# A change to a kernel

A Trainium2 kernel in raw Bass. Each change is traced through the code before it is run; then its result is given, and at the end why.

## The inputs

From the reference program:

~~~python
kernel_name = 'mk_conv_preact_d2_conv_nchw256_r4_98800e'
~~~

The reference program's inputs, by name, type and shape:

~~~text
x: float32 [16, 64, 56, 56]
L0_conv_bn_gamma: float32 [64]
L0_conv_bn_beta: float32 [64]
L0_conv_bn_mean: float32 [64]
L0_conv_bn_var: float32 [64]
L0_conv_qk_w: float32 [128, 64]
L0_conv_v_w: float32 [64, 64]
L1_conv_w_out: float32 [64, 64]
L1_conv_b_out: float32 [64]
~~~

## The kernel

This version passes the check below. Parts that the changes do not touch are left out, as marked.

~~~python
from contextlib import ExitStack
import concourse.bass as bass
from concourse import mybir
F32 = mybir.dt.float32
ALU = mybir.AluOpType
ACT = mybir.ActivationFunctionType
AX_X = mybir.AxisListType.X
P = 128
B, C, H, W = 16, 64, 56, 56
HW = H * W
BP = B // 2
BANK = 512
WS = 7
NI = H // WS
S = WS * WS
SP = 64
# ... lines 17 to 19 left out
UNITS = BP * NI
VW = 48
ATT_SCALE = 16 ** -0.5
BN_EPS = 1e-6
GN_EPS = 1e-5
CHUNKS = 7
STATS_UNIT = 6
STATS_OF = [range(CHUNKS + (BP - 1) * CHUNKS * q // (4 * STATS_UNIT), CHUNKS + (BP - 1) * CHUNKS * (q + 1) // (4 * STATS_UNIT))
            for q in range(4 * STATS_UNIT)]
TV = 0
PV = 0
PEEL = STATS_UNIT + 1
PAIRS_OF_TURN = [slice(0, 1), slice(1, BP), slice(0, BP)]
KS = 5
R = 2
RG = 8
GR = H // RG
HR = GR + 2 * R
WP = W + 2 * R
HALO = HR * WP
RAW = HR * W
PIX = GR * W
LH = 8
HD = C // LH
NK = KS * KS
CH = HD // 2
TILE = CH * (GR + R) * (W + R)
HALF_PLANE = [(0, 0), (0, 1), (0, 2)] + [(dy, dx) for dy in (1, 2) for dx in range(-2, 3)]
# ... lines 48 to 50 left out
def region(dy, dx):
    rows = GR + dy
    c0 = min(R, R - dx)
    return R - dy, rows, c0, W + abs(dx)
def segments(rows, cols):
    if rows * cols <= BANK:
# ... lines 57 to 70 stand in the diff
LAST_GROUP = 2
LAST_TO = 50e3
LAST_RUN = 1
SOFT_SAME = 4
SOFT_FROM = 0.0
MARGIN = dict(dve=0.0, pool=0.0)
SOFT_RUN = 1
def tile_columns(task):
    if task[0] == "s":
        _, rows, _, cols = region(*HALF_PLANE[task[1]])
        return CH * rows * cols
    return CH * PIX
def span(eng, columns, instructions=1):
    return columns * RATES[eng][0] + instructions * RATES[eng][1]
MODEL = []
def plan(scores, values, soft_first=SOFT_STEPS, soft_last=0, norm_first=False, group=GROUP, scores_to=SCORES_TO,
         soft_run=SOFT_RUN):
    s = [("s", t, a) for t0 in range(0, S_TILES, 2) for a in range(2)
         for t in range(t0, min(t0 + 2, S_TILES))] if scores else []
    v = [list(range(NK)), list(range(NK))] if values else [[], []]
    n_s = len(s)
    free = {"dve": 0.0, "pool": 0.0, "pe": 0.0, "act": 0.0}
    used_up = {"dve": [], "pool": []}
    flying = []
    unsummed = [NK, NK]
    unscored = [2] * S_TILES
    copied = {}
    steps = []
    norms = [(1e3, (2, 1))] if norm_first else []
    softs = [(SOFT_FROM, (1, m)) for m in range(soft_first, SOFT_STEPS)]
    exps = {"todo": min(SUB_PARTS, max(0, MAX_PARTS + SUB_PARTS - soft_first)), "end": 0.0, "run": 0}
    def act(ready, length, step):
        start = max(free["act"], ready)
        free["act"] = start + length
        steps.append((start, len(steps), step))
        return free["act"]
    def sum_until(time):
        while flying and min(flying)[0] <= time:
            end, who, task, columns = min(flying)
            flying.remove(min(flying))
            start = max(free["pe"], end)
            if task[0] == "s" and task[1] >= 2:
                start = max(start, copied[task[1] - 2])
            free["pe"] = start + span("pe", columns)
            used_up[who].append(free["pe"])
            steps.append((end, len(steps), (who, task)))
            if task[0] == "s":
                unscored[task[1]] -= 1
            if task[0] == "s" and not unscored[task[1]]:
                copied[task[1]] = act(free["pe"], 2 * span("act", PIX), ("copy", task[1]))
                if task[1] == S_TILES - 1:
                    softs.extend((copied[task[1]], (0, m)) for m in range(soft_last))
            if task[0] == "v":
                unsummed[task[1]] -= len(task[2])
                if not unsummed[task[1]]:
                    if task[1] == 0 or not scores:
                        norms.append((free["pe"], (1, task[1])))
                    if scores:
                        act(end, CH * span("act", RAW) + span("act", CH * PIX), ("pixels", task[1]))
    def vector_step(time, wait):
        if norms and (norms[0][0] <= time + 300 or wait):
            ready, step = norms.pop(0)
            start = max(time, ready)
            steps.append((start, len(steps), ("norm", step)))
            free["dve"] = start + span("dve", CH * PIX)
            return True
        if not softs or (exps["run"] >= soft_run and not wait):
            return False
        ready, (offset, m) = softs[0]
        if m >= MAX_PARTS + SUB_PARTS:
            ready = max(ready, exps["end"])
        if ready > time + 300 and not wait:
            return False
        softs.pop(0)
        exps["run"] += 1
        start = max(time, ready)
        steps.append((start, len(steps), ("soft", (offset, m))))
        sub = MAX_PARTS <= m < MAX_PARTS + SUB_PARTS
        free["dve"] = start + span("dve", KS * PIX if sub else 6 * PIX if m == SOFT_STEPS - 1 else NK * PIX // MAX_PARTS)
        if sub:
            exps["end"] = act(free["dve"], span("act", KS * PIX), ("exp", (offset, m - MAX_PARTS)))
            exps["todo"] -= offset
        return True
    while s or v[0] or v[1]:
        start = {}
        for w in ("dve", "pool"):
            n = len(used_up[w]) + sum(f[1] == w for f in flying)
            start[w] = free[w] if n < SLOTS[w] else \
                max(free[w], used_up[w][n - SLOTS[w]] if n - SLOTS[w] < len(used_up[w]) else float("inf"))
        who = "dve" if start["dve"] <= start["pool"] else "pool"
        time = start[who]
        if flying and min(flying)[0] <= time:
            sum_until(min(flying)[0])
            continue
        if who == "dve" and vector_step(time, False):
            continue
        half = 0 if v[0] else 1
        can_v = v[half] and exps["todo"] <= 0 and not any(n == (2, 1) for _, n in norms) and \
            (half == 0 or not (unsummed[0] or norms))
        can_s = s and (s[0][2] == 0 or time >= LATE_PIXELS or not norm_first)
        due = (n_s - len(s)) * (scores_to - SCORES_FROM) < n_s * (time - SCORES_FROM)
        if can_s and (due or not can_v):
            task = s.pop(0) + (who == "dve",)
            columns = tile_columns(task)
            length = span(who, columns)
            if who == "dve":
                columns //= 2
                length += span(who, columns)
        elif can_v:
            n = group if who == "dve" else 1
            task = ("v", half, tuple(v[half][:n]))
            v[half] = v[half][n:]
            columns = CH * PIX
            length = (2 * len(task[2]) - 1) * span(who, columns)
        else:
            if who == "dve" and not flying and vector_step(time, True):
                continue
            free[who] = time + 200
            continue
        if who == "dve":
            exps["run"] = 0
        free[who] = time + length
        flying.append((time + length + MARGIN[who], who, task, columns))
    sum_until(float("inf"))
    while vector_step(free["dve"], True):
        pass
    MODEL.append(max(free.values()))
    return [step for _, _, step in sorted(steps)]
ONLY_S = plan(True, False, soft_last=SOFT_SAME)
SECOND = plan(True, True, soft_first=SOFT_SAME, soft_last=SOFT_SAME, scores_to=SECOND_TO, soft_run=SECOND_RUN)
FULL = plan(True, True, soft_first=SOFT_SAME, soft_last=SOFT_SAME, norm_first=True)
LAST = plan(True, True, soft_first=SOFT_SAME, soft_last=SOFT_STEPS, norm_first=True, scores_to=LAST_TO,
            soft_run=LAST_RUN, group=LAST_GROUP)
ONLY_V = plan(False, True, norm_first=True, group=GROUP_LAST)
def count(steps, who):
    return sum(1 for w, _ in steps if w == who)
def copies_until(steps, t):
    copies = [task for kind, task in steps if kind == "copy"]
    return copies.index(t) + 1 if t >= 0 else 0
def links(steps):
    return sum((1 if t[0] == "s" else 2 * len(t[2]) - 2) for w, t in steps if w == "dve")
def before(j, number):
    if isinstance(j, int) and j < 2:
        return j * number(ONLY_S)
    if isinstance(j, int) and j == LH:
        return before(LH - 1, number) + number(LAST)
# ... lines 217 to 228 stand in the diff
    attn_dram = nc.dram_tensor("attn_dram", (2, C, BP, RG, PIX), F32).ap()
    x_rows = x.rearrange("(bp b2) c h w -> (b2 c) bp (h w)", b2=2)
    out_rows = out.rearrange("(bp b2) c h w -> (b2 c) bp (h w)", b2=2)
    attn_rows = attn_dram.rearrange("b2 c bp rg n -> (b2 c) bp (rg n)")
    with ExitStack() as ctx:
        def sem(name):
            return ctx.enter_context(nc.semaphore(name))
        consts = ctx.enter_context(nc.sbuf_tensor("consts", [P, 2400], F32))
        arena = ctx.enter_context(nc.sbuf_tensor("arena", [P, 50400], F32))
        PS = ctx.enter_context(nc.psum_tensor("PS", [P, 8, BANK], F32))
        used = [0, 0]
        def const(n):
            used[0] += n
            assert used[0] <= 2400
            return consts[:, used[0] - n:used[0]]
        def room(n):
            used[1] += n
            assert used[1] <= 50400, used[1]
            return arena[:, used[1] - n:used[1]]
# ... lines 248 to 250 left out
        w_nat = [const(P) for _ in range(4)]
# ... lines 252 to 256 left out
        chunk_stats = const(UNITS * 6)
# ... lines 258 to 265 left out
        row_par = const(2 * C)
        no_rows = const(R * W)
        t_scale, t_bias, t_tmp = const(BP), const(BP), const(BP)
        xs = room(BP * HW).rearrange("p (b n) -> p b n", b=BP)
        tok = [room(UT) for _ in range(2)]
        qk_sb = [[room(UT + SP) for _ in range(2)] for _ in range(2)]
        v_ch = [room(2 * 4 * SP).rearrange("p (e r s) -> p e r s", e=2, r=4) for _ in range(2)]
        k_bd = [room(2 * HEADS_R * S).rearrange("p (r h s) -> p r h s", r=2, h=HEADS_R) for _ in range(4)]
        v_bd = [[room(16 * VW).rearrange("p (g n) -> p g n", n=VW) for _ in range(2)] for _ in range(2)]
        probs = [room(HEADS_R * SP).rearrange("p (h s) -> p h s", s=SP) for _ in range(4)]
        row_max = [room(HEADS_R) for _ in range(2)]
        probs_T = [room(4 * P).rearrange("p (j n) -> p j n", j=4) for _ in range(2)]
        rden = [room(HEADS_R) for _ in range(2)]
        o_tok = [room(2 * 2 * 2 * C).rearrange("p (e u b c) -> p e u b c", b=2, e=2, u=2) for _ in range(2)]
        res = [room(UT) for _ in range(2)]
# ... lines 281 to 298 stand in the diff
        at_in = [room(HW) for _ in range(BP)]
        x_loaded = [sem(f"x_loaded{i}") for i in range(BP)]
        par_loaded = sem("par_loaded")
        w_zeroed = sem("w_zeroed")
        masks_ready = sem("masks_ready")
# ... lines 304 to 328 left out
        x1_stats = sem("x1_stats")
        res_ready = sem("res_ready")
        added = sem("added")
        pair_ready = sem("pair_ready")
        sel_done = sem("sel_done")
        row_par_ready = sem("row_par_ready")
        no_rows_ready = sem("no_rows_ready")
        edges_stored = sem("edges_stored")
        pads_zeroed = sem("pads_zeroed")
        x1_stored = sem("x1_stored")
        raw_loaded = [sem("raw_loaded0"), sem("raw_loaded1")]
        scaled = sem("scaled")
        xh_ready = sem("xh_ready")
        dprod = sem("dprod")
        dprod_used = sem("dprod_used")
        pprod = sem("pprod")
        pprod_used = sem("pprod_used")
        dlink = sem("dlink")
# ... lines 347 to 350 left out
        lden_done = sem("lden_done")
        lsum_done = sem("lsum_done")
        out_norm = sem("out_norm")
# ... lines 354 to 360 left out
        def unit_pixels(u):
            off = (u // NI) * HW + (u % NI) * W
            first = arena[:, off:off + 1] if isinstance(u, int) else arena[:, bass.ds(off, 1)]
            return bass.AP(first.tensor, first.offset, [list(first.ap[0]), [1, NI], [NI * W, WS], [NI, WS]])
        def of_pair(t, u):
            return t[:, u // NI:u // NI + 1] if isinstance(u, int) else t[:, bass.ds(u // NI, 1)]
        def residue(buf, e, r):
            return buf[:, e * ELT + r:e * ELT + r + 4 * (SP - 1) + 1:4]
        def units(eng, unit, peel=1):
            for u in range(peel):
                unit(u, u % 2, u == 0, False)
            with eng.Fori(0, (UNITS - 1 - peel) // 2) as i:
                unit(peel + 2 * i, peel % 2, False, False)
                unit(peel + 1 + 2 * i, 1 - peel % 2, False, False)
            for u in range(peel + (UNITS - 1 - peel) // 2 * 2, UNITS):
                unit(u, u % 2, False, u == UNITS - 1)
        def heads(eng, iteration, looped=LH - 4):
            iteration(0, 0, True, False, ONLY_S)
            iteration(1, 1, True, True, SECOND)
            with eng.Fori(0, looped // 2) as i:
                iteration(2 + 2 * i, 0, True, True, FULL)
                iteration(3 + 2 * i, 1, True, True, FULL)
            for j in range(2 + looped, LH):
                iteration(j, j % 2, True, True, FULL if j + 1 < LH else LAST)
            iteration(LH, 0, False, True, ONLY_V)
        def multiply(eng, task, jp, buf):
            if task[0] == "s":
                _, t, a, _ = task
                dy, dx = HALF_PLANE[t]
                r0, rows, c0, cols = region(dy, dx)
                X = xh[jp][:, a * CH:(a + 1) * CH]
                tile = buf[:, 0:CH * rows * cols].rearrange("p (c h w) -> p c h w", c=CH, h=rows)
                return [(tile, X[:, :, r0:r0 + rows, c0:c0 + cols],
                         X[:, :, r0 + dy:r0 + dy + rows, c0 + dx:c0 + dx + cols])]
            _, half, ks = task
            X = xh[1 - jp][:, half * CH:(half + 1) * CH]
            ops = []
            for m, k in enumerate(ks):
                dst = dve_extra[m % 2] if m else buf[:, 0:CH * PIX]
                dy, dx = ALL_SHIFTS[k]
                weight = sc[1 - jp][:, k, :].rearrange("p (h w) -> p h w", w=W)
                ops.append((dst.rearrange("p (c h w) -> p c h w", c=CH, h=GR),
                            X[:, :, R + dy:R + dy + GR, R + dx:R + dx + W],
                            weight.unsqueeze(1).to_broadcast([P, CH, GR, W])))
            return ops
        def last_tile(steps, match, producers):
            return max(n for n, (who, t) in enumerate(steps) if who in producers and match(t))
        def await_sums(eng, j, steps, match):
            last = last_tile(steps, match, ("dve", "pool"))
            who = steps[last][0]
            eng.wait_ge(dprod_used if who == "dve" else pprod_used,
                        tiles_before(j, who) + count(steps[:last + 1], who))
        def await_products(eng, j, steps, half):
            for who, made in (("dve", dprod), ("pool", pprod)):
                last = last_tile(steps, lambda t: t[:2] == ("v", half), (who,))
                eng.wait_ge(made, tiles_before(j, who) + count(steps[:last + 1], who))
        def await_operands(eng, j, task, seen):
            if task[0] == "s" and task[2] not in seen:
                seen.add(task[2])
                eng.wait_ge(xh_ready, 2 * j + task[2] + 1)
# ... lines 421 to 424 left out
        def _(sp):
            sp.dma_start(xs[:, 0, :], x_rows[:, 0, :]).then_inc(x_loaded[0], 16)
            sp.wait_ge(w_zeroed, 1)
            for b2 in range(2):
                rows = slice(b2 * C, (b2 + 1) * C)
                sp.dma_start(w_nat[b2][:, rows], qk_w).then_inc(par_loaded, 16)
                sp.dma_start(w_nat[2][rows, rows], v_w).then_inc(par_loaded, 16)
                sp.dma_start(w_nat[3][rows, rows], w_out).then_inc(par_loaded, 16)
                for n, v in enumerate((bn_gamma, bn_beta, bn_mean, bn_var, b_out)):
                    sp.dma_start(par[rows, n:n + 1], v.rearrange("(c o) -> c o", o=1)).then_inc(par_loaded, 16)
            for bp in range(1, BP):
                sp.dma_start(xs[:, bp, :], x_rows[:, bp, :]).then_inc(x_loaded[bp], 16)
            sp.wait_ge(no_rows_ready, 1)
            sp.dma_start(x1_flat[0:1, 0:R * W], no_rows[0:1, :]).then_inc(edges_stored, 16)
            sp.dma_start(x1_flat[0:1, R * W + 2 * C * BP * HW:], no_rows[0:1, :]).then_inc(edges_stored, 16)
            for bp in range(BP):
                sp.wait_ge(added, NI * (bp + 1))
                sp.dma_start(x1_dram[:, bp, :], xs[:, bp, :]).then_inc(x1_stored, 16)
# ... lines 443 to 453 stand in the diff
                    dst = attn_dram[b2, c0:c0 + CH] if isinstance(j, int) else attn_dram[b2, bass.ds(c0, CH)]
                    sp.dma_start(dst.rearrange("c bp rg n -> (bp rg) c n"),
# ... lines 456 to 463 stand in the diff
            def iteration(j, jp, do_s, do_v, steps):
# ... lines 465 to 479 stand in the diff
                if bp >= early_pairs:
                    reload_x1(bp)
                sp.dma_start(at_in[bp], attn_rows[:, bp, :]).then_inc(attn_loaded[bp], 16)
            for bp in range(BP):
                sp.wait_ge(fin_ready, 2 * bp + 2)
                sp.dma_start(out_rows[:, bp, :], x1_in[bp]).then_inc(out_stored, 16)
            sp.wait_ge(out_stored, 16 * BP)
        @block.gpsimd
        def _(pool):
# ... lines 489 to 501 left out
            nc.gpsimd.affine_select(out=groups, in_=groups, compare_op=ALU.is_ge, fill=0.0, base=0,
                                    pattern=[[-2, C], [0, 2]], channel_multiplier=1)
            for n in range(2):
                nc.gpsimd.affine_select(out=row_sel[:, n * C:(n + 1) * C], in_=row_sel[:, n * C:(n + 1) * C],
                                        compare_op=ALU.is_ge, fill=0.0, base=RG * BP * n, pattern=[[1, C]],
# ... lines 507 to 537 left out
            def expand_keys(k, up):
                b2, e = k // 2, k % 2
                for r in range(2):
                    keys = residue(qk_sb[up][b2], e, 2 + r)[:, 0:S]
# ... lines 542 to 549 left out
            def unit(u, up, first, last):
                for k in range(4):
                    if k % 2 == 0:
                        pool.wait_ge(proj_copied, 3 * u + k // 2 + 1)
                    if not first:
                        pool.wait_ge(s_done, 4 * u + k - 3)
                    expand_keys(k, up)
                    if k == 1 and not (isinstance(u, int) and u < 2):
                        add_residual(u - 2, up)
            units(pool, unit, peel=2)
            add_residual(UNITS - 2, 0)
            add_residual(UNITS - 1, 1)
            pool.wait_ge(x1_stored, 16 * BP)
            pool.wait_ge(x1_stats, UNITS)
            for q in xh:
                nc.gpsimd.memset(q[:, :, :, 0:R], 0.0)
                i = nc.gpsimd.memset(q[:, :, :, R + W:WP], 0.0)
# ... lines 567 to 581 stand in the diff
        @block.scalar
        def _(act):
            act.wait_ge(wT_ready, 1)
            nc.scalar.activation(bn_inv, bn_off, ACT.Sqrt).then_inc(sq_out, 1)
            def group_roots(turn):
# ... lines 587 to 597 left out
            def copy_qk(u, up, b2):
                act.wait_ge(proj_done, 3 * u + b2 + 1)
                nc.scalar.activation(qk_sb[up][b2][:, 0:UT], PS[:, 0, 0:UT], ACT.Copy).then_inc(proj_copied, 1)
# ... lines 601 to 604 left out
            def place_values(u, up, e):
                act.wait_ge(vtr_done, u + 1)
                groups = PS[:, 1, e * 2 * P:(e + 1) * 2 * P].rearrange("p (g n) -> p g n", n=16)
                for h in range(2):
                    rows = slice(h * SP, h * SP + S)
                    i = nc.scalar.activation(v_bd[up][e][rows, :, h * 16:h * 16 + 16], groups[rows], ACT.Copy)
                i.then_inc(vbd_ready, 1)
# ... lines 612 to 615 left out
            def copy_transposed(n, k, ready=True):
                act.wait_ge(pt_done, n + 1)
                if not (isinstance(n, int) and n < 2):
# ... lines 619 to 622 left out
            for b2 in range(2):
                copy_qk(0, 0, b2)
            copy_v(0, 0)
            def unit(u, up, first, last):
                for k in range(4):
                    n = 4 * u + k
                    if not (first and k == 0):
                        copy_transposed(n - 1, (k - 1) % 4)
                    exponentials(n, k)
                    if k - PV in (0, 1):
                        place_values(u, up, k - PV)
                    if not last:
                        if k == 0:
                            gather(u + 1, 1 - up)
                        elif k < 3:
                            copy_qk(u + 1, 1 - up, k - 1)
                        else:
                            copy_v(u + 1, 1 - up)
                if isinstance(u, int) and u == STATS_UNIT:
# ... lines 642 to 645 left out
            copy_transposed(4 * UNITS - 1, 3)
            group_roots(2)
            nc.scalar.preload_act_table(ACT.Exp)
            act.wait_ge(row_par_ready, 1)
            def param(n, c):
                return row_par[:, n * C + c:n * C + c + 1] if isinstance(c, int) else \
# ... lines 652 to 661 stand in the diff
                for n, h in enumerate((0, R + GR)):
                    rows = xh[jp][:, a * CH:(a + 1) * CH, h:h + R, R:R + W]
                    i = nc.scalar.activation(rows, rows, ACT.Copy, scale=edge[:, n:n + 1])
                i.then_inc(xh_ready, 1)
            def copy_scores(j, jp, t, steps):
                await_sums(act, j, steps, lambda task: task[:2] == ("s", t))
# ... lines 668 to 670 left out
                for sy, sx, py, px in {(dy, dx, 0, 0), (-dy, -dx, -dy, -dx)}:
                    top, left = R + py - r0, R + px - c0
                    dst = sc[jp][:, slot_of(sy, sx), :].rearrange("p (h w) -> p h w", w=W)
                    for s, (a, b) in enumerate(segs):
# ... lines 675 to 677 left out
                        src = PS[:, 2 * (t % 2) + s, 0:(b - a) * cols].rearrange("p (h w) -> p h w", w=cols)
                        i = nc.scalar.activation(dst[:, lo - top:hi - top], src[:, lo - a:hi - a, left:left + W],
                                                 ACT.Copy)
                i.then_inc(sc_copied, 1)
            def iteration(j, jp, do_s, do_v, steps):
                if not do_s:
                    return
                if isinstance(j, int) and j == 0:
                    for head in range(2):
                        for a in range(2):
                            normalise_half(head, head, a)
                else:
                    act.wait_ge(dprod, tiles_before(j, "dve"))
                    act.wait_ge(pprod, tiles_before(j, "pool"))
                for kind, task in steps:
                    if kind == "copy":
                        copy_scores(j, jp, task, steps)
                    elif kind == "exp":
                        offset, m = task
                        act.wait_ge(lsub_done, SUB_PARTS * (j - offset) + m + 1)
                        v = sc[(jp + offset) % 2][:, m * KS:(m + 1) * KS, :].rearrange("p k n -> p (k n)")
                        nc.scalar.activation(v, v, ACT.Exp).then_inc(lexp_done, 1)
                    elif kind == "pixels" and not (isinstance(j, int) and j + 1 >= LH):
                        await_products(act, j, steps, task)
                        normalise_half(j + 1, 1 - jp, task)
            heads(act, iteration)
        @block.vector
        def _(dve):
            steps = [0]
            def step(i):
                steps[0] += 1
                i.then_inc(st, 1)
                dve.wait_ge(st, steps[0])
# ... lines 711 to 775 left out
            def normalise(n, k, up):
                b2, e = k // 2, k % 2
# ... lines 778 to 788 left out
            def order_tokens(u, up):
# ... lines 790 to 792 left out
                for e in range(2):
                    src = PS[:, 7, e * 2 * P:(e + 1) * 2 * P].rearrange("p (h r s) -> p h r s", h=2, r=2)[:, :, :, 0:S]
                    dst = res[up][:, e * ELT:(e + 1) * ELT].rearrange("p (s r h) -> p h r s", r=2, h=2)
                    nc.vector.tensor_copy(dst, src).then_inc(res_ready, 1)
# ... lines 797 to 812 left out
            def unit_stats(u):
                s = chunk_stats[:, 6 * u:6 * u + 6] if isinstance(u, int) else chunk_stats[:, bass.ds(6 * u, 6)]
                nc.vector.bn_stats(s, unit_pixels(u)).then_inc(x1_stats, 1)
# ... lines 816 to 822 left out
            dve.wait_ge(x1_stats, UNITS)
# ... lines 824 to 829 left out
            nc.vector.tensor_copy(row_par, PS[:, 2, 0:2 * C]).then_inc(row_par_ready, 1)
            dve.wait_ge(pads_zeroed, 1)
            def norm_half(j, jp, a):
                if not (isinstance(j, int) and j == 0 and a == 0):
                    dve.wait_ge(o_stored, 64 * j + 32 * a)
                nc.vector.tensor_tensor(o_loc, PS[:, 4:8, 0:PIX],
                                        lden[jp].unsqueeze(1).to_broadcast([P, CH, PIX]),
                                        ALU.mult).then_inc(out_norm, 1)
            def softmax_step(j, jp, m):
# ... lines 839 to 847 left out
                if m < SUB_PARTS:
                    if m == 0:
                        dve.wait_ge(lmax_done, MAX_PARTS * (j + 1))
                    v = sc[jp][:, m * KS:(m + 1) * KS, :]
                    nc.vector.tensor_tensor(v, v, smax.unsqueeze(1).to_broadcast([P, KS, PIX]),
# ... lines 853 to 855 left out
                if m < MAX_PARTS:
                    if m == 0:
                        dve.wait_ge(lexp_done, SUB_PARTS * (j + 1))
                    nc.vector.tensor_reduce(lsum[:, m * w:(m + 1) * w],
                                            sc[jp][:, :, m * w:(m + 1) * w].rearrange("p k n -> p n k"),
# ... lines 861 to 863 left out
                nc.vector.reciprocal(lden[jp], lsum).then_inc(lden_done, 1)
            def iteration(j, jp, do_s, do_v, steps):
                n, done = 0, tiles_before(j, "dve")
                linked = before(j, links)
                seen = set()
                for who, task in steps:
                    if who == "norm":
                        offset, half = task
                        dve.wait_ge(lden_done, j - offset + 1)
                        if offset == 1:
                            await_sums(dve, j, steps, lambda t: t[:2] == ("v", half))
                        else:
                            dve.wait_ge(dprod_used, tiles_before(j, "dve"))
                            dve.wait_ge(pprod_used, tiles_before(j, "pool"))
                        norm_half(j - offset, (jp + offset) % 2, half)
                    if who == "soft":
                        offset, m = task
                        softmax_step(j - offset, (jp + offset) % 2, m)
# ... lines 882 to 890 stand in the diff
                        w = CH // 2 * rows * cols
                        nc.vector.tensor_tensor(*ops[0], ALU.mult).then_inc(dlink, 1)
                        linked += 1
                        dve.wait_ge(dlink, linked)
                        nc.vector.tensor_tensor(buf[:, 0:w], buf[:, 0:w], buf[:, w:2 * w], ALU.add).then_inc(dprod, 1)
                    elif len(ops) == 1:
                        nc.vector.tensor_tensor(*ops[0], ALU.mult).then_inc(dprod, 1)
                    else:
                        total = buf[:, 0:CH * PIX]
                        nc.vector.tensor_tensor(*ops[0], ALU.mult).then_inc(dlink, 1)
                        dve.wait_ge(dprod, done + n)
# ... lines 902 to 919 left out
            heads(dve, iteration)
# ... lines 921 to 929 left out
        def _(pe):
# ... lines 931 to 941 left out
            def project_qk(u, up, b2):
                if b2 == 0:
                    pe.wait_ge(tok_ready, u + 1)
                if not (isinstance(u, int) and u == 0 and b2 == 0):
                    pe.wait_ge(proj_copied, 3 * u + b2)
                nc.tensor.matmul(PS[:, 0, 0:UT], wqk_T[b2], tok[up], start=True, stop=True).then_inc(proj_done, 1)
# ... lines 948 to 959 left out
            def scores(n, k, up):
                b2, e = k // 2, k % 2
# ... lines 962 to 968 left out
            def transpose_probs(n, k):
                pe.wait_ge(exp_done, n + 1)
                if not (isinstance(n, int) and n < 2):
# ... lines 972 to 976 left out
            def weigh_values(n, k, up, vbd):
                b2, e = k // 2, k % 2
                pe.wait_ge(pt_copied, n + 1)
                pe.wait_ge(vbd_ready, vbd)
                if not (isinstance(n, int) and n == 0):
                    pe.wait_ge(norm_done, n)
                for j in range(4):
                    g = b2 * 4 + j
# ... lines 985 to 987 left out
            def transpose_output(u, up):
                pe.wait_ge(norm_done, 4 * u + 4)
                if not (isinstance(u, int) and u == 0):
# ... lines 991 to 995 left out
                i.then_inc(ot_done, 1)
            for b2 in range(2):
                project_qk(0, 0, b2)
            project_v(0, 0)
            def unit(u, up, first, last):
                for k in range(4):
                    n = 4 * u + k
                    scores(n, k, up)
                    if k == TV:
                        transpose_v(u, up)
                    if not (first and k == 0):
                        transpose_probs(n - 1, (k - 1) % 4)
                    if not (first and k < 2):
                        m = (k - 2) % 4
                        weigh_values(n - 2, m, up if k >= 2 else 1 - up,
                                     2 * u + m % 2 + 1 - (0 if k >= 2 else 2))
                    if not last:
# ... lines 1013 to 1016 left out
                    if k == 3 and not first:
                        transpose_output(u - 1, 1 - up)
                    if isinstance(u, int) and u == STATS_UNIT and k >= 2:
                        pe.wait_ge(vbd_ready, 2 * u + 2)
                        pair_means(1, k - 2)
                if isinstance(u, int) and u == STATS_UNIT:
                    pe.wait_ge(sq_in, 2)
            units(pe, unit, peel=PEEL)
            transpose_probs(4 * UNITS - 1, 3)
            for k in (2, 3):
                weigh_values(4 * UNITS - 4 + k, k, 1, 2 * UNITS)
            transpose_output(UNITS - 1, 1)
# ... lines 1029 to 1033 left out
            for n in range(2):
                for b2 in range(2):
                    i = nc.tensor.matmul(PS[b2 * C:(b2 + 1) * C, 2, n * C:(n + 1) * C], row_sel[0:2 * BP, n * C:(n + 1) * C],
                                         pair_T[0:2 * BP, b2 * C:(b2 + 1) * C], start=True, stop=True)
            i.then_inc(sel_done, 1)
            def iteration(j, jp, do_s, do_v, steps):
                made = {"dve": tiles_before(j, "dve"), "pool": tiles_before(j, "pool")}
                n = {"dve": 0, "pool": 0}
                tiles = [step for step in steps if step[0] in ("dve", "pool")]
                sums = {}
                for _, task in tiles:
                    sums.setdefault(task[:2], []).append(task)
                for who, task in tiles:
# ... lines 1047 to 1053 stand in the diff
                        _, t, a, folded = task
                        chans = CH // 2 if folded else CH
                        _, rows, _, cols = region(*HALF_PLANE[t])
                        if first and not (isinstance(j, int) and j == 0 and t < 2):
                            pe.wait_ge(sc_copied, S_TILES * j + copies_until(steps, t - 2))
                        for c in range(chans):
                            for s, (lo, hi) in enumerate(segments(rows, cols)):
                                i = nc.tensor.matmul(
                                    PS[:, 2 * (t % 2) + s, 0:(hi - lo) * cols], ident,
                                    buf[:, (c * rows + lo) * cols:(c * rows + hi) * cols],
                                    start=(first and c == 0), stop=(last and c == chans - 1))
                        i.then_inc(used_up, 1)
                    else:
                        _, half, ks = task
                        if first and not (isinstance(j, int) and j == 1 and half == 0):
                            pe.wait_ge(out_norm, 2 * (j - 1) + half)
                        for c in range(CH):
                            i = nc.tensor.matmul(PS[:, 4 + c, 0:PIX], ident, buf[:, c * PIX:(c + 1) * PIX],
                                                 start=first, stop=last)
                        i.then_inc(used_up, 1)
            heads(pe, iteration)
            for bp in range(BP):
                pe.wait_ge(attn_loaded[bp], 16)
                for g in range(2):
                    if bp:
                        pe.wait_ge(fin_ready, 2 * bp + g - 1)
                    for k in range(4 * g, 4 * g + 4):
                        i = nc.tensor.matmul(PS[:, k, 0:PIX], wout_T, at_in[bp][:, k * PIX:(k + 1) * PIX],
# ... lines 1082 to 1085 left out
def kernel(**inputs):
# ... lines 1087 to 1092 left out
    for name in _INS:
        a = _np.ascontiguousarray(inputs[name])
        arrays[f"in_{name}_dram"] = a
        args.append(nc.dram_tensor(f"in_{name}_dram", a.shape, _mybir.dt.from_np(a.dtype), kind="ExternalInput").ap())
    args.append(nc.dram_tensor("out_dram", (B, C, H, W), _mybir.dt.float32, kind="ExternalOutput").ap())
# ... lines 1098 to 1100 left out
~~~

## The check

Each version is built for the chip and then run in the instruction-level simulator with its race detector on. The run must end, and the outputs must be finite and agree with the reference within bounds. A version can fail by a data race, a semaphore race, a deadlock, NaN or inf, wrong values, a read of memory that it has not written, or a refusal by the build. The simulator fills memory that was never written with NaN and refuses most reads of bytes that still belong to an earlier tile.

## Change 1, to the kernel above

~~~diff
--- before.py
+++ after.py
@@ -57,14 +57,14 @@
         return [(0, rows)]
     half = (rows + 1) // 2
     return [(0, half), (half, rows)]
-SLOTS = {"dve": 2, "pool": 2}
+SLOTS = {"dve": 2, "pool": 3}
 S_TILES = len(HALF_PLANE)
 MAX_PARTS, SUB_PARTS = 4, KS
 SOFT_STEPS = 2 * MAX_PARTS + SUB_PARTS + 1
 RATES = {"dve": (1.04, 130.0), "pool": (2.15, 150.0), "pe": (1.67, 0.0), "act": (0.85, 250.0)}
-GROUP = 3
+GROUP = 4
 GROUP_LAST = 6
-SCORES_FROM, SCORES_TO = 0.0, 117.5e3
+SCORES_FROM, SCORES_TO = 0.0, 130e3
 LATE_PIXELS = 6e3
 SECOND_TO = 130e3
 SECOND_RUN = 2
@@ -217,12 +217,14 @@
     return number(ONLY_S) + number(SECOND) + (j - 2) * number(FULL)
 def tiles_before(j, who):
     return before(j, lambda steps: count(steps, who))
-def slot(jp, j, n, who):
-    if isinstance(j, int) and (j < 2 or j == LH):
-        first = tiles_before(j, who)
+def slot_free(j, n, who):
+    if n >= SLOTS[who]:
+        return tiles_before(j, who) + n + 1 - SLOTS[who]
+    if isinstance(j, int):
+        earlier = [[ONLY_S, SECOND, FULL, FULL, FULL, FULL, FULL, LAST][j - 1]]
     else:
-        first = tiles_before(2 + jp, who)
-    return (first + n) % SLOTS[who]
+        earlier = [SECOND, FULL]
+    return tiles_before(j, who) - min((count(steps, who) - 1 - n) % SLOTS[who] for steps in earlier)
 def build(nc, x, bn_gamma, bn_beta, bn_mean, bn_var, qk_w, v_w, w_out, b_out, out):
     x1_flat = nc.dram_tensor("x1_dram", (1, 2 * C * BP * HW + 2 * R * W), F32).ap()
     x1_dram = x1_flat[0:1, R * W:R * W + 2 * C * BP * HW].rearrange("o (p bp n) -> p (o bp) n", p=2 * C, bp=BP)
@@ -281,18 +283,21 @@
         window_end = used[1]
         assert used[1] <= 50400
         used[1] = 0
-        raw = [room(CH * RAW).rearrange("p (c n) -> p c n", c=CH) for _ in range(2)]
+        raw = room(CH * RAW)
+        smax, lsum = room(PIX), room(PIX)
+        lden = [room(PIX)]
         xh, sc = [], []
         for _ in range(2):
             xh.append(room(HD * HALO).rearrange("p (c h w) -> p c h w", c=HD, h=HR))
             sc.append(room(NK * PIX).rearrange("p (k n) -> p k n", k=NK))
-        early_pairs = (used[1] - HD * HALO - NK * PIX) // HW
-        dve_ring = [room(TILE) for _ in range(SLOTS['dve'])]
+            if len(sc) == 1:
+                room(-used[1] % HW % 128)
+                early_pairs = used[1] // HW
+        raw_first = [raw] + [sc[1].rearrange("p k n -> p (k n)")[:, n * CH * RAW:(n + 1) * CH * RAW] for n in range(3)]
+        dve_ring = [room(TILE) for _ in range(SLOTS["dve"])]
         dve_extra = [room(CH * PIX) for _ in range(2)]
-        pool_ring = [room(TILE) for _ in range(SLOTS['pool'])]
-        smax = room(PIX)
-        lsum = room(PIX)
-        lden = [room(PIX) for _ in range(2)]
+        pool_ring = [room(TILE) for _ in range(SLOTS["pool"])]
+        lden.append(room(PIX))
         o_loc = room(CH * PIX).rearrange("p (c n) -> p c n", c=CH)
         used[1] = 0
         x1_in = [room(HW) for _ in range(BP)]
@@ -443,11 +448,12 @@
             sp.wait_ge(x1_stored, 16 * BP)
             sp.wait_ge(edges_stored, 32)
             def load_half(j, a):
+                buf = (raw_first[2 * j + a] if isinstance(j, int) and j < 2 else raw).rearrange("p (c n) -> p c n", c=CH)
                 for b2 in range(2):
                     off = b2 * C * BP * HW + (j * HD + a * CH) * BP * HW
                     at = x1_flat[0:1, off:off + 1] if isinstance(j, int) else x1_flat[0:1, bass.ds(off, 1)]
                     src = bass.AP(at.tensor, at.offset, [[PIX, C], [BP * HW, CH], [1, RAW]])
-                    sp.dma_start(raw[a][b2 * C:(b2 + 1) * C], src).then_inc(raw_loaded[a], 16)
+                    sp.dma_start(buf[b2 * C:(b2 + 1) * C], src).then_inc(raw_loaded[a], 16)
             def store_half(j, a):
                 for b2 in range(2):
                     c0 = j * HD + a * CH
@@ -456,8 +462,6 @@
                                  o_loc[b2 * C:(b2 + 1) * C]).then_inc(o_stored, 16)
             for j in range(2):
                 for a in range(2):
-                    if j:
-                        sp.wait_ge(xh_ready, a + 1)
                     load_half(j, a)
             def reload_x1(bp):
                 sp.dma_start(x1_in[bp], x1_dram[:, bp, :]).then_inc(x1_reloaded[bp], 16)
@@ -465,15 +469,17 @@
                 if isinstance(j, int) and j == LH:
                     sp.wait_ge(dprod, tiles_before(LH, "dve"))
                     sp.wait_ge(pprod, tiles_before(LH, "pool"))
+                    sp.wait_ge(out_norm, 2 * (LH - 1))
+                    sp.wait_ge(lden_done, LH)
                     for bp in range(early_pairs):
                         reload_x1(bp)
                 for a in range(2):
+                    if do_s and do_v and not (isinstance(j, int) and j + 1 >= LH):
+                        sp.wait_ge(xh_ready, 2 * (j + 1) + a)
+                        load_half(j + 1, a)
                     if do_v:
                         sp.wait_ge(out_norm, 2 * (j - 1) + a + 1)
                         store_half(j - 1, a)
-                    if not isinstance(j, int) or j + 2 < LH:
-                        sp.wait_ge(xh_ready, 2 * (j + 1) + a + 1)
-                        load_half(j + 2, a)
             heads(sp, iteration)
             sp.wait_ge(o_stored, 16 * 4 * LH)
             for bp in range(BP):
@@ -567,15 +573,15 @@
             i.then_inc(pads_zeroed, 1)
             pool.wait_ge(pads_zeroed, 1)
             def iteration(j, jp, do_s, do_v, steps):
-                n, done = 0, tiles_before(j, "pool")
+                n = 0
                 seen = set()
                 for who, task in steps:
                     if who != "pool":
                         continue
                     await_operands(pool, j, task, seen)
-                    if not (isinstance(j, int) and j == 0 and n < SLOTS['pool']):
-                        pool.wait_ge(pprod_used, done + n + 1 - SLOTS['pool'])
-                    (o, a, b), = multiply(pool, task, jp, pool_ring[slot(jp, j, n, "pool")])
+                    if not (isinstance(j, int) and j == 0 and n < SLOTS["pool"]):
+                        pool.wait_ge(pprod_used, slot_free(j, n, "pool"))
+                    (o, a, b), = multiply(pool, task, jp, pool_ring[n % SLOTS["pool"]])
                     nc.gpsimd.tensor_tensor(o, a, b, ALU.mult).then_inc(pprod, 1)
                     n += 1
             heads(pool, iteration)
@@ -652,10 +658,11 @@
                     row_par[:, bass.ds(n * C + c, 1)]
             def normalise_half(j, jp, a):
                 act.wait_ge(raw_loaded[a], 32 * (j + 1))
+                buf = (raw_first[2 * j + a] if isinstance(j, int) and j < 2 else raw).rearrange("p (c n) -> p c n", c=CH)
                 for c in range(CH):
                     chan = j * HD + a * CH + c
                     i = nc.scalar.activation(xh[jp][:, a * CH + c, :, R:R + W],
-                                             raw[a][:, c, :].rearrange("p (h w) -> p h w", w=W),
+                                             buf[:, c, :].rearrange("p (h w) -> p h w", w=W),
                                              ACT.Identity, bias=param(1, chan), scale=param(0, chan))
                 i.then_inc(scaled, 1)
                 act.wait_ge(scaled, 2 * j + a + 1)
@@ -882,9 +889,9 @@
                     if who != "dve":
                         continue
                     await_operands(dve, j, task, seen)
-                    if not (isinstance(j, int) and j == 0 and n < SLOTS['dve']):
-                        dve.wait_ge(dprod_used, done + n + 1 - SLOTS['dve'])
-                    buf = dve_ring[slot(jp, j, n, "dve")]
+                    if not (isinstance(j, int) and j == 0 and n < SLOTS["dve"]):
+                        dve.wait_ge(dprod_used, slot_free(j, n, "dve"))
+                    buf = dve_ring[n % SLOTS["dve"]]
                     ops = multiply(dve, task, jp, buf)
                     if task[0] == "s":
                         _, rows, _, cols = region(*HALF_PLANE[task[1]])
@@ -1047,7 +1054,7 @@
                     first, last = task == sums[task[:2]][0], task == sums[task[:2]][-1]
                     ring, ready, used_up = (dve_ring, dprod, dprod_used) if who == "dve" else \
                         (pool_ring, pprod, pprod_used)
-                    buf = ring[slot(jp, j, n[who], who)]
+                    buf = ring[n[who] % SLOTS[who]]
                     n[who] += 1
                     pe.wait_ge(ready, made[who] + n[who])
                     if task[0] == "s":
~~~

### Trace

1. The diff in order.
   - Plan constants: pool `SLOTS` 2→3, `GROUP` 3→4, `SCORES_TO` 130e3.
   - `slot` becomes `slot_free`, and ring indices become `n % SLOTS`.
   - Arena: one `raw`; `smax`, `lsum`, `lden[0]` move low; `raw_first` lays three first loads over `sc[1]`; `early_pairs` is computed anew.
   - SP: `load_half` picks its buffer; the `xh_ready` wait between the first heads' loads goes; loads move one iteration later; two waits are added at `j == LH`.
   - Pool, DVE and PE take the new slot indices; ACT reads `buf`.

2. Space, in fp32 columns. `CH`=4, `RAW`=616, `PIX`=392, `HD*HALO`=5280, `NK*PIX`=9800, `TILE`=2088.
   - `raw` 0–2464, `smax`/`lsum` to 3248, `lden[0]` to 3640, `xh[0]` to 8920, `sc[0]` to 18720.
   - The pad is (−18720 mod 3136) mod 128 = 96, which gives 18816 = 6·3136, so `early_pairs`=6.
   - `xh[1]` to 24096, `sc[1]` to 33896, DVE ring to 38072, extras to 41208, pool ring to 47472, `lden[1]` to 47864, `o_loc` to 49432.
   - The limit is 50400. The three `raw_first` slices need 7392 of the 9800 columns in `sc[1]`. Space closes.

3. Does `slot_free` release the right tile?
   - For n ≥ SLOTS it waits until tile n−SLOTS of this iteration is consumed: `tiles_before + n + 1 - SLOTS`.
   - For n < SLOTS the last earlier tile in slot n lies `(count-1-n) % SLOTS` from the end. Subtracting that distance gives exactly its count.
   - The list indexed by `j-1` has ONLY_S, SECOND, five FULL, LAST, which match heads 0 to 7. The symbolic case takes the minimum distance over SECOND and FULL, so it waits for at least enough.
   - The largest value is `tiles_before(j)`, which PE reaches from products of iteration j−1 alone. No cycle arises here.

4. `GROUP`=4 writes `dve_extra[m % 2]` for m=1,2,3. `GROUP_LAST`=6 already takes m to 5 through the same links code, part of which is left out. Nothing printed ties those links to three members.

5. Single `raw` in steady state, by hand.
   - SP iteration 1 waits `xh_ready` 4 (heads 0 and 1 normalised), loads (2,0), waits `out_norm` 1, stores (0,0), waits `xh_ready` 5, loads (2,1), waits `out_norm` 2, stores (0,1).
   - `xh_ready` 5 comes from ACT after (2,0) is read, so the overwrite of `raw` is ordered.
   - `out_norm` 2 is DVE's (2,1) norm in iteration 2. It needs `o_stored` 32, which is store (0,0), already issued.
   - Iteration 2 then waits `xh_ready` 6, produced by ACT in iteration 1 from the finished load (2,1).
   - Iteration 6 loads head 7 and iteration 7 loads nothing. No hang is found.

6. The early reload at `j == LH` writes 0–18816: `raw`, `smax`, `lsum`, `lden[0]`, `xh[0]`, `sc[0]`. `out_norm` 14 is head 6 half 1, the last read of `lden[0]`. `lden_done` 8 ends `smax` and `lsum`. The `dprod` and `pprod` waits end reads of `xh[0]` and `sc[0]`. The two added waits close this hunk.

7. The first loads. All four now go out after only `sp.wait_ge(x1_stored, 16 * BP)` and `sp.wait_ge(edges_stored, 32)`. Which older data lies under them?
   - (0,0) goes to 0–2464, inside `xs` pair 0.
   - (0,1) goes to 24096–26560. `xs` spans 0–25088, and pair 7 is 21952–25088. The load therefore overwrites 992 columns of pair 7, plus the start of `tok`.
   - (1,0) and (1,1) go to 26560–31488, in attention buffers.

8. Who still reads pair 7?
   - `nc.vector.bn_stats(s, unit_pixels(u)).then_inc(x1_stats, 1)`. `UNITS`=64. Unit 63 starts at 21952+392=22344 and reaches 22344+7+6·448+6·8 = 25087, so it reads columns inside 24096–25088.
   - These statistics are of x1, that is, pixels after the residual add. The call site is left out, but unit 63's read has to follow the `added` increment for unit 63.
   - SP's store of pair 7 waits `added` 64 as well. From there the store, `x1_stored` and load (0,1) form one chain, while DVE's read of unit 63 is a second chain from the same `added`. No SP wait is on `x1_stats`.
   - Pool does wait `x1_stats` before clearing the `xh` pads, and DVE waits it before later work. Neither precedes the SP loads.
   - In the old layout the two raw buffers covered 0–4928, pairs 0 and 1. Units 0 to 15 were read by DVE long before its own `res_ready` for later units, which leads to `added` and so to the store. That ordering does not reach unit 63.
   - The finding is a DMA write to SBUF that nothing orders with a DVE read of the same bytes.

9. Attention buffers under the other slices: could `tok` or `qk_sb` still be in use? The last residual add follows the last output transposes, which follow all projections, scores and values. `added` therefore orders these reads before the loads.

10. The removed `sp.wait_ge(xh_ready, a + 1)`.
    - `raw_loaded[0]` now receives 16 from each of four DMAs in flight: two of (0,0) and two of (1,0).
    - ACT waits `32 * (j + 1)` = 32 for head 0. One DMA of head 0 and one of head 1 could supply 32, or partial increments could mix.
    - The Trainium skill's DMA page says that completion is not FIFO per issuing engine, and that DMAs sharing one semaphore can meet a wait early. `raw_loaded[1]` has the same shape.
    - This is a second real fault: the wait can be met by different increments.

11. Weighing. Slots, space, reloads and the steady raw pipeline hold. Two orderings are missing at the start of the second phase: load (0,1) against the statistics of unit 63, and the shared counts on `raw_loaded`. Both are structural. The load is issued and writes before ACT, which first waits `row_par_ready`, reaches its `raw_loaded` wait. The unordered overwrite is therefore met first, and the semaphore race is the close second. The forecast is a data race.

Verdict before the run: it fails with a data race (chance of passing: 6 in 100).

### Result

The version failed with a data race.

~~~text
RaceCondition: Single-core race (core 0)
WRITE(arena) without proper synchronization with prior op READ(arena) which is DVE instruction #1563, but this WRITE is only synchronized with DVE instructions through #1562. The current op is SDMA packets on HWDGE queue of SP (qSPDynamicHW) engines 0,1,2,3,4,5,6,7,8,9,10,11,12,13,14,15 (#36 on engine 0).
Prior Instruction I-3172 : DVE BNStats wait:S[added]>=62 out=[dt.float32@consts_set+1661:[[2400, 128], [1, 6]]] in=[dt.float32@arena_set+22232:[[50400, 128], [1, 8], [448, 7], [8, 7]]]  update:S[x1_stats]++1
Current Instruction I-100 :  SP DMACopy out=[dt.float32@arena_set+24096:[[50400, 64], [616, 4], [1, 616]]] in=[dt.float32@x1_dram_set+100352:[[392, 64], [25088, 4], [1, 616]]] queue=qSPDynamicHW mode=Copy oob_is_err=True cce_op=AluOpType.bypass single_packet=False ant_dge_precooked=False  update:S[raw_loaded1]+=16
~~~

## Trying a fix

Steps 7 and 8 found this fault. SP #36, the write at 24096, is half of load (0,1). DVE #1563 starts at 22232 = 21952 + 5·56, so it is unit 61, waiting `added` 62 and reaching 24975. Units 62 and 63 overlap likewise. Step 10's shared `raw_loaded` counts are mended too.

~~~diff
--- before.py
+++ after.py
@@ -448,4 +448,5 @@
             sp.wait_ge(x1_stored, 16 * BP)
             sp.wait_ge(edges_stored, 32)
+            sp.wait_ge(x1_stats, UNITS)
             def load_half(j, a):
                 buf = (raw_first[2 * j + a] if isinstance(j, int) and j < 2 else raw).rearrange("p (c n) -> p c n", c=CH)
@@ -463,4 +464,6 @@
             for j in range(2):
                 for a in range(2):
+                    if j:
+                        sp.wait_ge(raw_loaded[a], 32)
                     load_half(j, a)
             def reload_x1(bp):
~~~

`x1_stats` at `UNITS` puts all 64 statistics before the first load, and no statistic needs those loads, so no cycle is added. Waiting `raw_loaded[a]` 32 orders head 1's increments after those that ACT counts for head 0, without waiting for `xh_ready`. Later loads already follow ACT's waits. No space or count changes. The remaining risk is a second fault in the left-out DVE link code under `GROUP` 4, or in an attention buffer under `sc[1]`. Chance of passing: 85 in 100.

The patched version passed the check.

The run confirms the two added waits together; the patched version was not run on a chip. The #36 in the message belongs to the SDMA packets on engine 0; the SP instruction is I-100. The `x1_stats` wait cures the overwrite. It also holds load (0, 0), whose DMA the failing run did not report, so it could stand before load (0, 1). The `raw_loaded[a]` wait is not proven alone. It gives up the overlap of head 0's and head 1's loads of one half; a semaphore per first load would keep it.

## Why change 1 failed

A DMA write must be ordered, directly or through a chain of waits, after the completion of every earlier read of the bytes by a compute instruction of another engine. The rule comes from the code and the message. `x1_stored` shows that Pool's additions and SP's stores are over, and does not prove that the last `bn_stats`, of units 61 to 63, are over. By the message, the DMA was ordered only after DVE instructions up to the one before unit 61's. In the earlier kernel the raw buffers lay over pairs 0 and 1 only, whose statistics are much older; likely DVE's later residual work ordered them.

On a chip the program is exposed too: the Trainium skill's architecture page calls unsynchronised access to one memory a real hazard. Whether the store's latency would hide it is not run.

No run reported the shared `raw_loaded` counts, but the rule is plain. Where DMAs raise the semaphore, as here, an increment that a `wait_ge` does not count must be ordered after that wait or after the increments it counted. The removed `xh_ready` wait gave the first order.

The trace in hindsight. Steps 7 and 8 decided it, on the layout sums of step 2. Step 8 worked unit 63; the message names unit 61, an earlier member of the same unordered tail. Step 7 understates load (0,1): `PS[:, 0, 0:UT]` lies in one bank, so `UT` is at most 512, and the 1472 columns past `xs` cover both `tok` buffers and reach `qk_sb`. Step 3's largest value, `tiles_before(j)`, holds only for n < SLOTS; later tiles wait for more, namely for tiles of their own iteration that were made SLOTS earlier, so this adds no cycle. Step 8's remark on the old layout, step 9's residual ordering and step 4's `dve_extra` links rest partly on left-out lines.

The failing run does not test step 10, since it stopped at the overwrite that step 11 expected first. The patched version mends both faults, so its pass does not show that the second alone would have failed. It keeps the slot indices of step 3, `GROUP` 4 of step 4, the single `raw` of step 5 and the early reload of step 6 as the change wrote them, and its pass agrees with those steps.

To carry over. When a change moves a DMA destination onto an older phase's buffer, list every last reader of those columns and find a wait that follows each reader's own completion; a wait on another consumer of the same data does not cover it unless that consumer is itself ordered after the reader. When a wait between loads is dropped, check whether they share a semaphore.
